# A change to a kernel

A Trainium2 kernel in raw Bass. Each change is traced through the code before it is run; then its result is given, and at the end why.

## The inputs

From the reference program:

~~~python
kernel_name = 'mk_xattn_ffn_d1_seqx_r4_41db5a'
~~~

The reference program's inputs, by name, type and shape:

~~~text
x: float32 [8, 256, 256]
ctx_1024: float32 [8, 120, 256]
mask_SxS2_bk1: bool [256, 120]
mask_BxS2_bf0: bool [8, 120]
L0_xattn_Wq: float32 [256, 256]
L0_xattn_bq: float32 [256]
L0_xattn_Wk: float32 [256, 256]
L0_xattn_bk: float32 [256]
L0_xattn_Wv: float32 [256, 256]
L0_xattn_bv: float32 [256]
L0_xattn_Wo: float32 [256, 256]
L0_xattn_bo: float32 [256]
L0_ffn_router_w: float32 [256, 8]
L0_ffn_router_b: float32 [8]
L0_ffn_expert_w: float32 [8, 256, 256]
L0_ffn_expert_b: float32 [8, 256]
~~~

## The kernel

This version passes the check below. Parts that the changes do not touch are left out, as marked.

~~~python
from contextlib import ExitStack
import concourse.bass as bass
from concourse import mybir
F32 = mybir.dt.float32
F32R = mybir.dt.float32r
BF16 = mybir.dt.bfloat16
U8 = mybir.dt.uint8
U32 = mybir.dt.uint32
I32 = mybir.dt.int32
ALU = mybir.AluOpType
ACT = mybir.ActivationFunctionType
AX_X = mybir.AxisListType.X
P = 128
BIG = float(2 ** 100)
EPS = 1e-5
def xattn_moe_kernel(nc, x, ctx_in, attn_mask, key_mask, Wq, Wk, Wv, Wo, bq_bk, bv, bo,
                     router_w, router_b, expert_w, expert_b, out):
    B, T, D = x.shape
    S = key_mask.shape[0] - 8
    E = router_w.shape[1]
    H = 16
    DK = D // H
    SCALE = 1.0 / float(DK) ** 0.5
    KC = D // P
    TH = T // P
    G = 4
    NQ = H // G
    NP = TH * 2
# ... lines 29 to 48 stand in the diff
            return es.enter_context(nc.sbuf_tensor(name, shape, dt))
        def sem(name):
            return es.enter_context(nc.semaphore(name))
        identf = sb("identf", [P, P])
# ... lines 53 to 58 left out
        mhalf = sb("mhalf", [P, TH])
        w_nat = sb("w_nat", [P, 4, KC, D])
        e_nat = sb("e_nat", [P, E, D])
        eH = sb("eH", [P, KC, E, D], F32R)
        eL = sb("eL", [P, KC, E, D], F32R)
# ... lines 64 to 68 left out
        eb = sb("eb", [E, D])
# ... lines 70 to 73 left out
        xr = sb("xr", [P, NT, CW])
# ... lines 75 to 94 left out
        ou = sb("ou", [P, H // G, T])
        rd = sb("rd", [P, TH, H])
        on = sb("on", [P, TH, D])
# ... lines 98 to 118 stand in the diff
        trin = sb("trin", [P, E, E])
        sbk = sb("sbk", [P, E])
# ... lines 121 to 139 stand in the diff
        lg = sb("lg", [P, TH, E])
        mx8 = sb("mx8", [P, TH, 8])
        ix8 = sb("ix8", [P, TH, 8], U32)
        ixf = sb("ixf", [P, TH])
# ... lines 144 to 151 stand in the diff
        RT = ps[6]
        RTk = RT[:, :].rearrange("p (k t) -> p k t", k=KC)
        TRk = TR[:, :].rearrange("p (k t) -> p k t", k=KC)
        PJk = PJ[:, :].rearrange("p (k t) -> p k t", k=KC)
        OVg = OV[:, :].rearrange("p (g t) -> p g t", g=2)
# ... lines 157 to 182 stand in the diff
            return slice(TH * b, TH * b + TH)
        @block.sync
        def _(sp):
# ... lines 186 to 195 left out
            sp.dma_start(rb_b[:, :], router_b.partition_broadcast(P)).then_inc(s("d_bias"), 16)
            sp.dma_start(eb[:, :], expert_b).then_inc(s("d_bias"), 16)
            sp.dma_start(r_nat[:, :, :], router_w.rearrange("(k p) e -> p k e", p=P)).then_inc(s("d_bias"), 16)
            for b in range(2, B):
# ... lines 200 to 207 stand in the diff
            sp.wait_ge(s("v_eb"), 1)
            sp.dma_start(bias_d.rearrange("n e d -> e n d"), ebs[:, :, :].bitcast(F32)).then_inc(s("d_ebs"), 16)
# ... lines 210 to 233 stand in the diff
            pool.memset(identf[:, :], 0.0).then_inc(c, 1)
# ... lines 235 to 251 left out
            pool.affine_select(out=sel[:, :, :], in_=sel[:, :, :], compare_op=ALU.not_equal, fill=1.0,
                               base=0, pattern=[[-1, M0], [0, S]], channel_multiplier=1).then_inc(c, 1)
            def late_constants():
                n = s("c_late")
                pool.iota(iota8[:, :], pattern=[[1, E]], base=0, channel_multiplier=0,
                          allow_small_or_imprecise_dtypes=True).then_inc(n, 1)
                pool.memset(utri[:, :], 1.0).then_inc(n, 1)
                pool.memset(tri8[:, :, :], 1.0).then_inc(n, 1)
# ... lines 260 to 275 stand in the diff
                                   base=0, pattern=[[1, E], [-1, E]], channel_multiplier=0).then_inc(n, 1)
            def rsqrt1(b):
                pool.wait_ge(s("v_ve1"), b + 1)
                if b >= 1:
                    pool.wait_ge(s("v_xn"), b)
                pool.tensor_tensor(rs1[:, :], ve1[:, :], mhalf[:, :], ALU.pow).then_inc(s("g_r1"), 1)
            def add_bo(b):
                if b == 0:
                    pool.wait_ge(s("d_bias"), 16 * 5)
                pool.wait_ge(s("v_xn"), b + 1)
                pool.tensor_tensor(xr[:, tiles(b), 0:D], xr[:, tiles(b), 0:D], bo_b[:, :].unsqueeze(1).to_broadcast([P, TH, D]),
# ... lines 287 to 300 stand in the diff
                pool.indirect_dma_start(out_rows, bass.IndirectOffsetOnAxis(
                    ap=hb[:, j % HR, C_ID:C_ID + 1].bitcast(U32), axis=0), ob[:, j % HR, :], None,
                    bounds_check=B * T - 1, oob_is_err=False).then_inc(s(f"d_o{j % HR}"), 16)
# ... lines 304 to 306 left out
                pool.tensor_copy(eH[:, k, e0:e0 + 2, :], e_nat[:, e0:e0 + 2, :]).then_inc(s("g_eH"), 1)
# ... lines 308 to 314 left out
            for i in ITER:
                A, C = i + 2, i - 1
                if i == -1:
                    late_constants()
                if A + 1 < B:
                    rsqrt1(A + 1)
# ... lines 321 to 346 stand in the diff
        RTb = RT[:, 0:KC * T // 2].bitcast(BF16).rearrange("p (c t) -> p c t", c=KC)
        @block.tensor
        def _(pe):
            def three(out_ap, l, r):
                n = 0
                for k in range(KC):
                    for a, c in ((l[0], r[0]), (l[0], r[1]), (l[1], r[0])):
                        n += 1
                        t = pe.matmul(out_ap, a(k), c(k), start=(n == 1), stop=(n == 3 * KC))
                return t
            def turn4(bank, src):
                for k in range(KC):
                    for h in range(TH):
                        t = pe.transpose(bank[:, k, h * P:(h + 1) * P], src(h, k), identf[:, :])
                return t
# ... lines 362 to 439 left out
            def c_out_turn(b):
                pe.wait_ge(s("a_ov"), 2 * b + 2)
                for h, bank in enumerate((TR, PJ)):
                    if h == 0:
                        read("v_va", b + 3)
                    else:
                        read("v_x1", b - 1)
                        read("v_qL", b + 2)
                    for g in range(H // G):
                        t = pe.transpose(bank[:, g * P:(g + 1) * P], ou[:, g, h * P:(h + 1) * P], identf[:, :])
                    t.then_inc(s("p_ot"), 1)
            def c_norm_turn(b):
                pe.wait_ge(s("v_on"), TH * (b + 1))
                turn4(TRk, lambda h, k: on[:, h, k * P:(k + 1) * P]).then_inc(s("p_on"), 1)
            def c_project(b):
                pe.wait_ge(s("a_oT"), b + 1)
                if b == 0:
                    pe.wait_ge(s("d_w3"), 16)
                for h in range(TH):
                    t = full(PJk[:, h, :], lambda k: oT[:, k, h * P:(h + 1) * P], lambda k: w_nat[:, 3, k, :])
# ... lines 460 to 477 stand in the diff
            def r_ranks(b):
                pe.wait_ge(s("v_oh"), b + 1)
                if b >= 1:
                    pe.wait_ge(s("v_slot"), b)
# ... lines 482 to 526 stand in the diff
                    if m >= 2:
                        pe.wait_ge(s("v_by"), m - 1)
                    prod = PROD[m % 2].rearrange("p (o d) -> p o d", o=1)
                    pe.matmul(prod, oner[:, :], ebp[:, bass.ds(e, 1), :], start=True, stop=False)
                    for k in range(KC):
                        pe.matmul(prod, bH[:, m % 3, k, :], eH[:, k, bass.ds(e, 1), :], start=False, stop=False)
# ... lines 533 to 557 stand in the diff
            def keep_warm(n):
# ... lines 559 to 569 left out
            for i in ITER:
                A, M, C, R = i + 2, i + 1, i - 1, i - 2
                isA, isM, isS, isC, isR = (0 <= n < B for n in (A, M, i, C, R))
                for f in range(NF):
                    if f == 0:
                        if isS:
                            st(i, 0)
                        if i == -1:
                            mx(M, 0)
                            read("v_va", M)
                            a_keys(A)
# ... lines 581 to 589 stand in the diff
                            mx(M, 0)
                    if f == 3:
# ... lines 592 to 603 stand in the diff
                                pe.wait_ge(s("v_on"), TH * C + 2)
                            read("v_qL", M)
                            a_x_turn(A)
                    if f == 4:
                        if isS:
                            st(i, 1)
                        if i == -1:
# ... lines 611 to 625 stand in the diff
                    if f == 6:
# ... lines 627 to 675 stand in the diff
                    if b or e:
                        act.wait_ge(s("p_pv"), NQ * b + 2 * e - 1 + r // 2)
                    act.activation(pr[:, r, :, :], SC[r][0:S, :], ACT.Exp, scale=SCALE).then_inc(s("a_exp"), 1)
# ... lines 679 to 701 left out
            def gate_exp(b):
                act.wait_ge(s("v_lc"), b + 1)
                act.activation(le[:, :, :], lc[:, :, :], ACT.Exp).then_inc(s("a_le"), 1)
            def norm_high(b):
                act.wait_ge(s("p_on"), b + 1)
                if b >= 1:
                    act.wait_ge(s("p_op"), b)
                act.activation(oT[:, :, :], TR[:, :], ACT.Copy).then_inc(s("a_oT"), 1)
            def hidden_high(b):
                act.wait_ge(s("p_hT"), b + 1)
# ... lines 712 to 734 stand in the diff
                act.activation(kpf[:, :], kp8[:, :], ACT.Copy, scale=-BIG).then_inc(s("a_mk"), 1)
                act.wait_ge(s("a_mk"), 2)
                mask_table(0)
            def mask_table(b):
                act.activation(tT[:, b, :, :], amf[:, :].unsqueeze(1).to_broadcast([P, KC, T]), ACT.Identity,
                               bias=kpf[:, b:b + 1]).then_inc(s("a_tT"), 1)
# ... lines 741 to 770 left out
            for i in ITER:
                A, M, C, R = i + 2, i + 1, i - 1, i - 2
                isA, isM, isS, isC, isR = (0 <= n < B for n in (A, M, i, C, R))
                for f in range(NF):
# ... lines 775 to 788 stand in the diff
                            keys_masked_high(A)
# ... lines 790 to 796 stand in the diff
                        if i == -1:
# ... lines 798 to 803 left out
                    if f == 5:
                        if isR:
                            gate_exp(R)
                        if isC:
                            norm_high(C)
# ... lines 809 to 816 stand in the diff
                            max_copy(M)
# ... lines 818 to 821 left out
                        if A + 1 < B:
# ... lines 823 to 832 stand in the diff
            def link(ins):
                cnt[0] += 1
                ins.then_inc(s("dve"), 1)
                v.wait_ge(s("dve"), cnt[0])
# ... lines 837 to 892 left out
            def route_logits(b):
# ... lines 894 to 903 left out
                link(i)
                link(v.tensor_scalar(ixf[:, :], ix8[:, :, 0], float(E - 1), None, ALU.min))
# ... lines 906 to 936 stand in the diff
                link(v.tensor_tensor(trin[:, :, :], tri8[:, :, :], nblk[:, :].unsqueeze(1).to_broadcast([P, E, E]), ALU.mult))
                link(v.tensor_reduce(sbk[:, :], trin[:, :, :], AX_X, ALU.add))
# ... lines 939 to 953 stand in the diff
                for r in range(NP):
                    v.wait_ge(s("p_mx"), 2 * NP * b + NP * h + r + 1)
# ... lines 956 to 958 left out
            def normalise(b):
# ... lines 960 to 969 left out
            def residual(b):
                v.wait_ge(s("p_op"), b + 1)
                v.wait_ge(s("g_xbo"), b + 1)
                v.tensor_tensor(xr[:, tiles(b), 0:D], xr[:, tiles(b), 0:D], PJk, ALU.add).then_inc(s("v_x1"), 1)
                v.wait_ge(s("v_x1"), b + 1)
                if b >= 1:
                    v.wait_ge(s("g_r2"), b)
# ... lines 977 to 1014 stand in the diff
            ln1_apply(0)
            v.wait_ge(s("d_bqk"), 16)
# ... lines 1017 to 1022 left out
            for i in ITER:
                A, M, C, R = i + 2, i + 1, i - 1, i - 2
                isA, isM, isS, isC, isR = (0 <= n < B for n in (A, M, i, C, R))
                for f in range(NF):
                    if f == 0:
                        if i == -1:
                            maxima(M, 0)
# ... lines 1030 to 1067 stand in the diff
                    if f == 6:
# ... lines 1069 to 1075 stand in the diff
                        if A + 1 < B:
# ... lines 1077 to 1097 stand in the diff
def _layouts(np, inputs):
    i = {n.replace("L0_xattn_", "").replace("L0_ffn_", ""): np.asarray(a) for n, a in inputs.items()}
    D, H = i["Wq"].shape[0], 16
    DK = D // H
# ... lines 1102 to 1104 left out
    B, S = ctx.shape[1:]
# ... lines 1106 to 1132 left out
~~~

## The check

Each version is built for the chip and then run in the instruction-level simulator with its race detector on. The run must end, and the outputs must be finite and agree with the reference within bounds. A version can fail by a data race, a semaphore race, a deadlock, NaN or inf, wrong values, a read of memory that it has not written, or a refusal by the build. The simulator fills memory that was never written with NaN and refuses most reads of bytes that still belong to an earlier tile.

## Change 1, to the kernel above

~~~diff
--- before.py
+++ after.py
@@ -29,20 +29,20 @@
     NF = 8
     NT = B * TH
     M0 = 8
-    SB = B - 2
-    NS = SB * TH
-    NB = NS + E - 1
+    FB = (0, 5, B)
+    NSP = [(FB[p + 1] - FB[p]) * TH for p in range(2)]
+    NBP = [n + E - 1 for n in NSP]
+    NB = sum(NBP)
     EP = E // 2
-    NU = TH * EP
     HR = 8
-    CW = D + 4
-    C_RS, C_NB, C_GATE, C_ID = D, D + 1, D + 2, D + 3
+    CW = 2 * D + 2
+    C_HN, C_GATE, C_ID = D, 2 * D, 2 * D + 1
+    NS = max(NSP)
     CAPR = P + NS * P
     U0 = CAPR // P
-    EARLY = 6
     es = ExitStack()
     bias_d = nc.dram_tensor("expert_bias_parts", [2, E, D], F32).ap()
-    rows_d = nc.dram_tensor("rows_by_expert", [E * CAPR, CW], F32).ap()
+    rows_d = [nc.dram_tensor(f"rows_by_expert_{p}", [E * CAPR, CW], F32).ap() for p in range(2)]
     out_rows = out.rearrange("b t d -> (b t) d")
     with es:
         def sb(name, shape, dt=F32):
@@ -98,21 +98,19 @@
         oT = sb("oT", [P, KC, T])
         st2 = sb("st2", [P, TH, 6])
         mv2 = sb("mv2", [P, TH, 2])
-        rs2 = sb("rs2", [P, TH])
+        rs2 = sb("rs2", [P, NT])
+        nb2 = sb("nb2", [P, NT])
         ve2 = sb("ve2", [P, TH])
-        hn = sb("hn", [P, TH, D])
         hT = sb("hT", [P, KC, T])
-        hH = sb("hH", [P, B - SB, KC, T], F32R)
-        hL = sb("hL", [P, B - SB, KC, T], F32R)
         utri = sb("utri", [P, P], BF16)
         onesb = sb("onesb", [P, P], BF16)
         tri8 = sb("tri8", [P, E, E])
         j128 = sb("j128", [P, E, NS])
-        jblk = sb("jblk", [P, NB])
-        jrow = sb("jrow", [P, NB])
+        jblk = sb("jblk", [P, NBP[0]])
+        jrow = sb("jrow", [P, NBP[0]])
         zer = sb("zer", [P, CW])
         oh = sb("oh", [P, NT, E], BF16)
-        cum = sb("cum", [P, NS + 1, E], BF16)
+        cum = sb("cum", [P, NT + 2, E], BF16)
         tot = sb("tot", [P, E])
         cmpn = sb("cmpn", [P, E, NS])
         nblk = sb("nblk", [P, E])
@@ -121,19 +119,18 @@
         endb = sb("endb", [P, E])
         first = sb("first", [P, E])
         rk = sb("rk", [P, TH, E])
-        slot = sb("slot", [P, NS], U32)
-        done = sb("done", [P, NB, E + 1])
-        mine = sb("mine", [P, NB, E])
-        place = sb("place", [P, NB, E])
-        bef = sb("bef", [P, NB])
+        slot = sb("slot", [P, NT], U32)
+        done = sb("done", [P, NBP[0], E + 1])
+        mine = sb("mine", [P, NBP[0], E])
+        place = sb("place", [P, NBP[0], E])
+        bef = sb("bef", [P, NBP[0]])
         be = sb("be", [P, NB], I32)
         ra = sb("ra", [P, NB], I32)
         hb = sb("hb", [P, HR, CW])
-        hnb = sb("hnb", [P, 2, D])
         ob = e_nat[:, 0:HR, :]
         ebs = sb("ebs", [E, 2, D], F32R)
-        ebp = sb("ebp", [33, E, D], F32R)
-        oner = sb("oner", [33, P], F32R)
+        ebp = sb("ebp", [P, E, D], F32R)
+        oner = sb("oner", [P, P], F32R)
         warm = sb("warm", [P, 512], BF16)
         bH = sb("bH", [P, 3, KC, P], F32R)
         bL = sb("bL", [P, 3, KC, P], F32R)
@@ -144,8 +141,6 @@
         lc = sb("lc", [P, TH, E])
         le = sb("le", [P, TH, E])
         sm = sb("sm", [P, TH])
-        dsp = sb("dsp", [P, 2, TH, E])
-        dT = sb("dT", [E, T])
         ps = [es.enter_context(nc.psum_tensor(f"ps{i}", [P, 512], F32)) for i in range(8)]
         TR, PJ, OV = ps[0], ps[1], ps[7]
         SC = ps[2:6]
@@ -157,26 +152,28 @@
         def tile_row(r):
             return slice(32 * r, 32 * r + 32)
         NCONST = 12
-        NLATE = 13
+        NLATE = 15
         S_ = {}
         def s(name):
             if name not in S_:
                 S_[name] = sem(name)
             return S_[name]
-        for n in ("d_w0 d_w1 d_w2 d_w3 d_e d_bqk d_mk d_bias d_z d_c0 d_c1 d_out d_sc d_ebs d_ebp "
-                  "c_pool c_late c_warm c_dve p_dn v_dn a_T a_dT g_eH g_e a_mk a_kbH a_kbL "
-                  "g_r1 g_r2 p_xT p_q p_k p_v p_st p_pv p_mx p_T p_ot p_on p_op p_hT p_lg p_dT p_bs "
-                  "a_tT a_xT a_qH a_kH a_exp a_oT a_hT a_hH a_hn a_le "
-                  "v_ve1 v_xn v_qL v_kL v_va v_mx v_on v_x1 v_ve2 v_nb v_hL v_lc v_oh v_dsp v_acc "
-                  "a_ov g_xbo p_rk v_slot v_be a_eb v_eb a_hb p_bT a_bH v_bL p_by v_by "
+        for n in ("d_w0 d_w1 d_w2 d_w3 d_e d_bqk d_mk d_bias d_z0 d_z1 d_c0 d_c1 d_sc d_ebs d_ebp "
+                  "c_pool c_late c_warm c_dve a_T g_eH g_e a_mk a_kbH a_kbL "
+                  "g_r1 g_r2 p_xT p_q p_k p_v p_st p_pv p_mx p_T p_ot p_on p_op p_hT p_lg "
+                  "a_tT a_xT a_qH a_kH a_exp a_oT a_hT a_hn a_le "
+                  "v_ve1 v_xn v_qL v_kL v_va v_mx v_on v_x1 v_ve2 v_nb v_lc v_oh "
+                  "a_ov g_xbo p_rk v_slot v_be a_eb v_eb p_bT a_bH v_bL p_by v_by "
                   "dve").split() + [f"d_x{b}" for b in range(B)] + [f"d_hb{i}" for i in range(HR)] + [f"d_o{i}" for i in range(HR)]:
             s(n)
         block = es.enter_context(nc.Block())
-        ITER = range(-1, B + 2)
-        UB = [(OV, PJ)[n % 2] for n in range(NU)] + [(OV, PJ, TR)[n % 3] for n in range(NU)]
-        def unit(u):
-            b, n = SB + u // NU, u % NU
-            return b, n // TH, n % TH, UB[u]
+        ITER = range(-1, B)
+        def phase(b):
+            return int(b >= FB[1])
+        def phase_of_block(j):
+            return int(j >= NBP[0])
+        def place_in_cum(t):
+            return t + phase(t // TH)
         TURN = [SC[0][:, 0:D], SC[1][:, 0:D]]
         PROD = [SC[2][:, 0:D], SC[3][:, 0:D]]
         def tiles(b):
@@ -200,8 +197,8 @@
                 load(b)
             sp.dma_start(e_nat[:, :, :], expert_w.rearrange("e (k p) d -> k p e d", p=P)[0]).then_inc(s("d_e"), 16)
             sp.wait_ge(s("c_dve"), 2)
-            sp.dma_start(rows_d.rearrange("(e r) d -> r e d", e=E)[0:P],
-                         zer[:, :].unsqueeze(1).to_broadcast([P, E, CW])).then_inc(s("d_z"), 16)
+            zeros = zer[:, :].unsqueeze(1).to_broadcast([P, E, CW])
+            sp.dma_start(rows_d[0].rearrange("(e r) d -> r e d", e=E)[0:P], zeros).then_inc(s("d_z0"), 16)
             sp.wait_ge(s("g_e"), EP)
             sp.dma_start(e_nat[:, :, :], expert_w.rearrange("e (k p) d -> k p e d", p=P)[1]).then_inc(s("d_e"), 16)
             sp.wait_ge(s("a_eb"), 1)
@@ -210,24 +207,23 @@
             sp.wait_ge(s("d_ebs"), 16)
             sp.wait_ge(s("c_late"), NLATE)
             for n in range(2):
-                sp.dma_start(ebp[32 * n:32 * n + 1, :, :].bitcast(F32), bias_d[n:n + 1]).then_inc(s("d_ebp"), 16)
+                sp.dma_start(ebp[n:n + 1, :, :].bitcast(F32), bias_d[n:n + 1]).then_inc(s("d_ebp"), 16)
+            sp.dma_start(rows_d[1].rearrange("(e r) d -> r e d", e=E)[0:P], zeros).then_inc(s("d_z1"), 16)
             def load_block(j):
+                p = int(j >= NBP[0])
                 if j >= HR:
                     sp.wait_ge(s(f"d_o{j % HR}"), 16 * (j // HR))
                 row = sp.value_load(ra[0:1, j:j + 1], min_val=0, max_val=E * CAPR - P)
-                sp.dma_start(hb[:, j % HR, :], rows_d[bass.ds(row, P), :]).then_inc(s(f"d_hb{j % HR}"), 16)
+                sp.dma_start(hb[:, j % HR, :], rows_d[p][bass.ds(row, P), :]).then_inc(s(f"d_hb{j % HR}"), 16)
             sp.wait_ge(s("g_e"), KC * EP)
-            sp.wait_ge(s("v_be"), 2)
-            sp.wait_ge(s("d_z"), 16)
-            sp.wait_ge(s("d_sc"), 16 * NS)
-            for j in range(NB):
-                load_block(j)
-            for t in range(NS, NT):
-                sp.wait_ge(s("v_dn"), (t // TH - SB) * NU + (EP - 1) * TH + t % TH + 1)
-                sp.dma_start(out[t // TH, (t % TH) * P:(t % TH + 1) * P, :], xr[:, t, 0:D]).then_inc(s("d_out"), 16)
+            for p in range(2):
+                sp.wait_ge(s("v_be"), 2 * p + 1)
+                sp.wait_ge(s(f"d_z{p}"), 16)
+                sp.wait_ge(s("d_sc"), 16 * TH * FB[p + 1])
+                for j in range(NBP[p]):
+                    load_block(NBP[0] * p + j)
             for i in range(HR):
                 sp.wait_ge(s(f"d_o{i}"), 16 * len([j for j in range(NB) if j % HR == i]))
-            sp.wait_ge(s("d_out"), 16 * (NT - NS))
         @block.gpsimd
         def _(pool):
             c = s("c_pool")
@@ -260,16 +256,18 @@
                 pool.memset(onesb[:, :], 1.0).then_inc(n, 1)
                 pool.iota(j128[:, :, :], pattern=[[CAPR, E], [P, NS]], base=P, channel_multiplier=0,
                           allow_small_or_imprecise_dtypes=True).then_inc(n, 1)
-                pool.iota(jrow[:, :], pattern=[[P, NB]], base=0, channel_multiplier=0,
+                pool.iota(jrow[:, :], pattern=[[P, NBP[0]]], base=0, channel_multiplier=0,
                           allow_small_or_imprecise_dtypes=True).then_inc(n, 1)
-                pool.iota(jblk[:, :], pattern=[[1, NB]], base=0, channel_multiplier=0,
+                pool.iota(jblk[:, :], pattern=[[1, NBP[0]]], base=0, channel_multiplier=0,
                           allow_small_or_imprecise_dtypes=True).then_inc(n, 1)
-                pool.iota(cum[:, 0, :], pattern=[[U0, E]], base=1, channel_multiplier=0,
-                          allow_small_or_imprecise_dtypes=True).then_inc(n, 1)
+                for p in range(2):
+                    pool.iota(cum[:, TH * FB[p] + p, :], pattern=[[U0, E]], base=1, channel_multiplier=0,
+                              allow_small_or_imprecise_dtypes=True).then_inc(n, 1)
                 pool.iota(xr[:, :, C_ID].bitcast(I32), pattern=[[P, NT]], base=0, channel_multiplier=1).then_inc(n, 1)
-                pool.memset(oner[:, :].bitcast(F32), 1.0).then_inc(n, 1)
+                pool.memset(oner[:, :].bitcast(F32), 0.0).then_inc(n, 1)
                 pool.memset(ebp[:, :, :].bitcast(F32), 0.0).then_inc(n, 1)
-                pool.wait_ge(n, NLATE - 2)
+                pool.wait_ge(n, NLATE - 3)
+                pool.memset(oner[0:2, :].bitcast(F32), 1.0).then_inc(n, 1)
                 pool.affine_select(out=utri[:, :], in_=utri[:, :], compare_op=ALU.is_gt, fill=0.0,
                                    base=0, pattern=[[1, P]], channel_multiplier=-1).then_inc(n, 1)
                 pool.affine_select(out=tri8[:, :, :], in_=tri8[:, :, :], compare_op=ALU.is_gt, fill=0.0,
@@ -287,14 +285,15 @@
                                    ALU.add).then_inc(s("g_xbo"), 1)
             def rsqrt2(b):
                 pool.wait_ge(s("v_ve2"), b + 1)
-                pool.tensor_tensor(xr[:, tiles(b), C_RS], ve2[:, :], mhalf[:, :], ALU.pow).then_inc(s("g_r2"), 1)
+                pool.tensor_tensor(rs2[:, tiles(b)], ve2[:, :], mhalf[:, :], ALU.pow).then_inc(s("g_r2"), 1)
             def scatter(b):
-                if b == 0:
-                    pool.wait_ge(s("d_z"), 16)
+                p = phase(b)
+                if b == FB[p]:
+                    pool.wait_ge(s(f"d_z{p}"), 16)
                     pool.wait_ge(s("c_late"), NLATE)
                 pool.wait_ge(s("v_slot"), b + 1)
                 for t in range(TH * b, TH * b + TH):
-                    pool.indirect_dma_start(rows_d, bass.IndirectOffsetOnAxis(ap=slot[:, t:t + 1], axis=0),
+                    pool.indirect_dma_start(rows_d[p], bass.IndirectOffsetOnAxis(ap=slot[:, t:t + 1], axis=0),
                                             xr[:, t, :], None).then_inc(s("d_sc"), 16)
             def store_block(j):
                 pool.wait_ge(s("v_by"), j + 1)
@@ -321,26 +320,21 @@
                     add_bo(A + 1)
                 for n in {-1: [0, 1], 0: [2, 3], 1: [4], 2: [5], 3: [6], 4: [7]}.get(i, []):
                     split_experts(n)
-                if i == B:
-                    for j in range(EARLY):
-                        store_block(j)
-                if 0 <= i - 2 < SB:
+                if 0 <= i - 2:
                     scatter(i - 2)
                 if 0 <= C < B:
                     rsqrt2(C)
-            for j in range(EARLY, NB):
+            store_block(0)
+            store_block(1)
+            rsqrt2(B - 1)
+            for j in range(2, 6):
                 store_block(j)
-        STEPS = {B: [[], [0], [1], [2], [3, 4], [5], [6, 7], [8]],
-                 B + 1: [[9, 10], [11], [12], [13], [14, 15], [16], [17, 18], [19, 20]]}
-        DENSE = {B: [[], [], [], [], [], [], [], [0]],
-                 B + 1: [[], [1], [2], [3], [4], [5], [6], [7]]}
-        SUMS = {B + 1: [[0], [], [1], [2], [3], [4], [5], [6]]}
-        LOADS = {B: [[], [0, 1], [2], [3, 4], [5], [6], [7, 8], [9, 10]],
-                 B + 1: [[11], [12, 13], [14], [15, 16], [17], [18], [], []]}
-        def at(table, i, f):
-            return table[i][f] if i in table else []
-        def left(table, n):
-            return range(max(sum(table[B + 1], [])) + 1, n)
+            scatter(B - 2)
+            for j in range(6, 9):
+                store_block(j)
+            scatter(B - 1)
+            for j in range(9, NB):
+                store_block(j)
         RT_LG = RT[:, 256:256 + TH * E].rearrange("p (h e) -> p h e", h=TH)
         RT_RK = RT[:, 272:272 + TH * E].rearrange("p (h e) -> p h e", h=TH)
         RT_TOT = RT[:, 288:288 + E]
@@ -460,18 +454,16 @@
                 t.then_inc(s("p_op"), 1)
             def c_hidden_turn(b):
                 pe.wait_ge(s("a_hn"), b + 1)
-                turn4(TRk, lambda h, k: hn[:, h, k * P:(k + 1) * P]).then_inc(s("p_hT"), 1)
+                turn4(TRk, lambda h, k: xr[:, TH * b + h, C_HN + k * P:C_HN + (k + 1) * P]).then_inc(s("p_hT"), 1)
             def c_logits(b):
                 pe.wait_ge(s("a_hT"), b + 1)
                 if b == 0:
                     pe.wait_ge(s("d_bias"), 16 * 5)
                 if b >= 1:
                     pe.wait_ge(s("v_lc"), b)
-                    pe.wait_ge(s("v_slot"), min(b, SB))
-                if b == SB:
+                    pe.wait_ge(s("v_slot"), b)
+                if b == FB[1]:
                     pe.wait_ge(s("v_be"), 2)
-                if b > SB:
-                    pe.wait_ge(s("v_acc"), b - SB)
                 for h in range(TH):
                     t = full(RT_LG[:, h, :], lambda k: hT[:, k, h * P:(h + 1) * P], lambda k: r_nat[:, k, :])
                 t.then_inc(s("p_lg"), 1)
@@ -482,45 +474,31 @@
                 for h in range(TH):
                     t = TH * b + h
                     pe.matmul(RT_RK[:, h, :], utri[:, :], oh[:, t, :], start=True, stop=False)
-                    m = pe.matmul(RT_RK[:, h, :], onesb[:, :], cum[:, t, :], start=False, stop=True)
-                if b == SB - 1:
-                    m = pe.matmul(RT_TOT, onesb[:, :], cum[:, NS, :], start=True, stop=True)
+                    m = pe.matmul(RT_RK[:, h, :], onesb[:, :], cum[:, place_in_cum(t), :], start=False, stop=True)
+                if b + 1 in FB:
+                    m = pe.matmul(RT_TOT, onesb[:, :], cum[:, place_in_cum(t) + 1, :], start=True, stop=True)
                 m.then_inc(s("p_rk"), 1)
-            def r_gates_turn(b):
-                pe.wait_ge(s("v_dsp"), b - SB + 1)
-                if b > SB:
-                    pe.wait_ge(s("v_acc"), b - SB)
-                for h in range(TH):
-                    t = pe.transpose(RT[0:E, h * P:(h + 1) * P], dsp[:, b % 2, h, :], identf[:, :])
-                t.then_inc(s("p_dT"), 1)
-            def r_bias(b):
-                pe.wait_ge(s("a_dT"), b - SB + 1)
-                for h in range(TH):
-                    t = pe.matmul(RTk[:, h, :], dT[:, h * P:(h + 1) * P], eb[:, :], start=True, stop=True)
-                t.then_inc(s("p_bs"), 1)
             experts = {}
-            def load_experts(js):
-                for j in js:
-                    if j == 0:
-                        pe.wait_ge(s("v_be"), 1)
-                    if j < NB:
-                        experts[j] = pe.value_load(be[0:1, j:j + 1], min_val=0, max_val=E - 1)
             def block_step(j):
                 if j < NB:
-                    pe.wait_ge(s("a_hb"), j + 1)
+                    if j in (0, NBP[0]):
+                        pe.wait_ge(s("v_be"), 2 * phase_of_block(j) + 2)
+                    experts[j] = pe.value_load(be[0:1, j:j + 1], min_val=0, max_val=E - 1)
+                    pe.wait_ge(s(f"d_hb{j % HR}"), 16 * (j // HR + 1))
                     if j == 0:
                         pe.wait_ge(s("v_mx"), 2 * NP * B)
+                        pe.wait_ge(s("a_exp"), 2 * NP * B)
                     if j >= 2:
                         pe.wait_ge(s("v_bL"), j - 1)
                     for k in range(KC):
-                        t = pe.transpose(TURN[j % 2][:, k * P:(k + 1) * P], hnb[:, j % 2, k * P:(k + 1) * P], identf[:, :])
+                        t = pe.transpose(TURN[j % 2][:, k * P:(k + 1) * P],
+                                         hb[:, j % HR, C_HN + k * P:C_HN + (k + 1) * P], identf[:, :])
                     t.then_inc(s("p_bT"), 1)
                 if j >= 2:
                     m = j - 2
                     e = experts.pop(m)
                     pe.wait_ge(s("v_bL"), m + 1)
                     if m == 0:
-                        pe.wait_ge(s("a_exp"), 2 * NQ * B)
                         pe.wait_ge(s("d_ebp"), 32)
                         pe.wait_ge(s("c_late"), NLATE)
                         pe.wait_ge(s("g_e"), KC * EP)
@@ -533,25 +511,6 @@
                         pe.matmul(prod, bH[:, m % 3, k, :], eL[:, k, bass.ds(e, 1), :], start=False, stop=False)
                         t = pe.matmul(prod, bL[:, m % 3, k, :], eH[:, k, bass.ds(e, 1), :], start=False, stop=(k == KC - 1))
                     t.then_inc(s("p_by"), 1)
-            def dense_unit(u):
-                b, p, h, bank = unit(u)
-                if u == 0:
-                    pe.wait_ge(s("g_e"), KC * EP)
-                if u % NU == 0:
-                    pe.wait_ge(s("v_hL"), b - SB + 1)
-                if u == 0:
-                    pe.wait_ge(s("a_ov"), 2 * B)
-                if bank is PJ:
-                    pe.wait_ge(s("v_x1"), B)
-                if bank is TR:
-                    pe.wait_ge(s("v_hL"), B - SB)
-                before = [w for w in range(u) if UB[w] is bank]
-                if before:
-                    pe.wait_ge(s("v_dn"), before[-1] + 1)
-                hi, lo = hH[:, b - SB, :, :], hL[:, b - SB, :, :]
-                three(bank[:, :].rearrange("p (e d) -> p e d", e=2),
-                      (lambda k: hi[:, k, h * P:(h + 1) * P], lambda k: lo[:, k, h * P:(h + 1) * P]),
-                      (lambda k: eH[:, k, 2 * p:2 * p + 2, :], lambda k: eL[:, k, 2 * p:2 * p + 2, :])).then_inc(s("p_dn"), 1)
             def read(name, b, per=1):
                 if 0 <= b < B:
                     pe.wait_ge(s(name), per * (b + 1))
@@ -581,9 +540,7 @@
                     if f == 1:
                         if isA and i >= 0:
                             a_values(A)
-                        if R == SB - 1:
-                            c_hidden_turn(R)
-                        elif isC:
+                        if isC:
                             c_out_turn(C)
                     if f == 2:
                         if isM and i >= 0:
@@ -592,12 +549,8 @@
                         if isS:
                             pv(i, 0)
                             pv(i, 1)
-                        if R == SB - 1:
-                            c_logits(R)
-                            c_out_turn(C)
-                        elif isR:
-                            if isC:
-                                pe.wait_ge(s("v_on"), TH * C + 1)
+                        if isR:
+                            pe.wait_ge(s("v_on"), TH * C + 1)
                             c_hidden_turn(R)
                         if isA:
                             if isC:
@@ -611,15 +564,11 @@
                             mx(M, 1)
                             a_values(A)
                     if f == 5:
-                        if R == SB - 1:
-                            r_ranks(R)
                         if isC:
                             if isR:
                                 pe.wait_ge(s("a_hT"), R + 1)
-                                if R >= SB:
-                                    pe.wait_ge(s("v_hL"), R - SB + 1)
                             c_norm_turn(C)
-                        if isR and R != SB - 1:
+                        if isR:
                             c_logits(R)
                         if isA:
                             a_queries(A)
@@ -627,49 +576,50 @@
                         if isM and i >= 0:
                             mx(M, 1)
                     if f == 7:
-                        if isR and R < SB - 1:
+                        if isR:
                             r_ranks(R)
-                        if isR and R >= SB:
-                            r_gates_turn(R)
                         if isS:
                             pv(i, 2)
                             pv(i, 3)
                         if isC:
                             read("v_qL", A)
                             c_project(C)
-                        if isR and R >= SB:
-                            r_bias(R)
                         if isM:
-                            if R < SB:
-                                read("v_slot", R)
+                            read("v_slot", R)
                             turn_max(M)
                         if A + 1 < B:
                             read("v_va", A)
                             a_keys(A + 1)
-                    for u in at(DENSE, i, f):
-                        dense_unit(u)
-                    load_experts(at(LOADS, i, f))
-                    for j in at(STEPS, i, f):
-                        block_step(j)
-            for j in left(STEPS, NB + 2):
+            c_out_turn(B - 1)
+            block_step(0)
+            block_step(1)
+            c_norm_turn(B - 1)
+            block_step(2)
+            c_project(B - 1)
+            block_step(3)
+            c_hidden_turn(B - 2)
+            block_step(4)
+            c_logits(B - 2)
+            block_step(5)
+            block_step(6)
+            pe.wait_ge(s("a_hT"), B - 1)
+            c_hidden_turn(B - 1)
+            r_ranks(B - 2)
+            block_step(7)
+            c_logits(B - 1)
+            block_step(8)
+            block_step(9)
+            block_step(10)
+            r_ranks(B - 1)
+            for j in range(11, NB + 2):
                 block_step(j)
-            for u in left(DENSE, 2 * NU):
-                dense_unit(u)
         @block.scalar
         def _(act):
-            def block_part(j):
-                if j < NB:
-                    act.wait_ge(s(f"d_hb{j % HR}"), 16 * (j // HR + 1))
-                    if j >= 2:
-                        act.wait_ge(s("p_bT"), j - 1)
-                    act.activation(hnb[:, j % 2, :], hb[:, j % HR, 0:D], ACT.Identity, scale=hb[:, j % HR, C_RS:C_RS + 1],
-                                   bias=hb[:, j % HR, C_NB:C_NB + 1]).then_inc(s("a_hb"), 1)
-                if 1 <= j <= NB:
-                    m = j - 1
-                    act.wait_ge(s("p_bT"), m + 1)
-                    if m >= 3:
-                        act.wait_ge(s("p_by"), m - 2)
-                    act.activation(bH[:, m % 3, :, :], TURN[m % 2], ACT.Copy).then_inc(s("a_bH"), 1)
+            def block_high(m):
+                act.wait_ge(s("p_bT"), m + 1)
+                if m >= 3:
+                    act.wait_ge(s("p_by"), m - 2)
+                act.activation(bH[:, m % 3, :, :], TURN[m % 2], ACT.Copy).then_inc(s("a_bH"), 1)
             def exp(b, e):
                 for r in range(NP):
                     act.wait_ge(s("p_st"), 2 * NP * b + NP * e + r + 1)
@@ -712,23 +662,16 @@
                 if b >= 1:
                     act.wait_ge(s("p_lg"), b)
                 act.activation(hT[:, :, :], TR[:, :], ACT.Copy).then_inc(s("a_hT"), 1)
-                if b >= SB:
-                    act.activation(hH[:, b - SB, :, :], TR[:, :], ACT.Copy).then_inc(s("a_hH"), 1)
             def max_copy(b):
                 act.wait_ge(s("p_T"), b + 1)
                 act.activation(tT[0:M0, b, :, :], RTb[0:M0], ACT.Copy).then_inc(s("a_T"), 1)
             def hidden(b):
                 act.wait_ge(s("v_nb"), b + 1)
-                if b >= 1:
-                    act.wait_ge(s("p_hT"), b)
                 for h in range(TH):
                     t = TH * b + h
-                    a = act.activation(hn[:, h, :], xr[:, t, 0:D], ACT.Identity, scale=xr[:, t, C_RS:C_RS + 1],
-                                       bias=xr[:, t, C_NB:C_NB + 1])
+                    a = act.activation(xr[:, t, C_HN:C_HN + D], xr[:, t, 0:D], ACT.Identity, scale=rs2[:, t:t + 1],
+                                       bias=nb2[:, t:t + 1])
                 a.then_inc(s("a_hn"), 1)
-            def gates_copy(b):
-                act.wait_ge(s("p_dT"), b - SB + 1)
-                act.activation(dT[:, :], RT[0:E, 0:T], ACT.Copy).then_inc(s("a_dT"), 1)
             def masks():
                 act.wait_ge(s("d_mk"), 32)
                 act.activation(amf[:, :], am8[:, :], ACT.Copy, scale=-BIG).then_inc(s("a_mk"), 1)
@@ -775,14 +718,10 @@
                     if f == 0:
                         if i == -1:
                             keys_high(A)
-                        if R == SB - 1:
-                            hidden(R)
                         if isS:
                             exp(i, 0)
                     if f == 1:
-                        if R == SB - 1:
-                            hidden_high(R)
-                        elif isR:
+                        if isR:
                             hidden(R)
                     if f == 2:
                         if isA and i >= 0:
@@ -790,7 +729,7 @@
                     if f == 3:
                         if isS:
                             out_copy(i, 0)
-                        if isR and R != SB - 1:
+                        if isR:
                             hidden_high(R)
                         if isA:
                             x_high(A)
@@ -809,8 +748,6 @@
                         if isA:
                             queries_high(A)
                     if f == 7:
-                        if isR and R >= SB:
-                            gates_copy(R)
                         if isS:
                             out_copy(i, 1)
                         if i == -1:
@@ -823,10 +760,24 @@
                             keys_high(A + 1)
                         if i == 0:
                             split_expert_bias()
-                    for j in at(STEPS, i, f):
-                        block_part(j)
-            for j in left(STEPS, NB + 3):
-                block_part(j)
+            block_high(0)
+            block_high(1)
+            norm_high(B - 1)
+            hidden(B - 2)
+            block_high(2)
+            block_high(3)
+            hidden_high(B - 2)
+            block_high(4)
+            hidden(B - 1)
+            block_high(5)
+            gate_exp(B - 2)
+            block_high(6)
+            hidden_high(B - 1)
+            block_high(7)
+            block_high(8)
+            gate_exp(B - 1)
+            for j in range(9, NB):
+                block_high(j)
         @block.vector
         def _(v):
             cnt = [0]
@@ -906,31 +857,26 @@
             def route_choice(b):
                 for h in range(TH):
                     i = v.tensor_scalar(oh[:, TH * b + h, :], iota8[:, :], ixf[:, h:h + 1], None, ALU.is_equal)
-                if b < SB:
-                    link(i)
-                    for h in range(TH):
-                        t = TH * b + h
-                        i = v.tensor_tensor(cum[:, t + 1, :], cum[:, t, :], oh[:, t, :], ALU.add)
-                        if h == 0:
-                            link(i)
+                link(i)
+                for h in range(TH):
+                    t = TH * b + h
+                    c = place_in_cum(t)
+                    i = v.tensor_tensor(cum[:, c + 1, :], cum[:, c, :], oh[:, t, :], ALU.add)
+                    if h == 0:
+                        link(i)
                 i.then_inc(s("v_oh"), 1)
                 v.wait_ge(s("a_le"), b + 1)
                 link(v.tensor_reduce(sm[:, :], le[:, :, :], AX_X, ALU.add))
-                i = v.reciprocal(xr[:, tiles(b), C_GATE], sm[:, :])
-                if b >= SB:
-                    link(i)
-                    for h in range(TH):
-                        i = v.tensor_scalar(dsp[:, b % 2, h, :], oh[:, TH * b + h, :],
-                                            xr[:, TH * b + h, C_GATE:C_GATE + 1], None, ALU.mult)
-                    i.then_inc(s("v_dsp"), 1)
+                v.reciprocal(xr[:, tiles(b), C_GATE], sm[:, :])
             def slots(b):
                 v.wait_ge(s("p_rk"), b + 1)
                 link(v.tensor_tensor(rk[:, :, :], RT_RK, oh[:, tiles(b), :], ALU.mult))
                 v.tensor_reduce(slot[:, tiles(b)], rk[:, :, :], AX_X, ALU.max).then_inc(s("v_slot"), 1)
-            def add_bias(b):
-                v.wait_ge(s("p_bs"), b - SB + 1)
-                v.tensor_tensor(xr[:, tiles(b), 0:D], xr[:, tiles(b), 0:D], RTk, ALU.add).then_inc(s("v_acc"), 1)
-            def blocks():
+            def blocks(p):
+                n, j0 = NBP[p], NBP[0] * p
+                if p == 0:
+                    v.wait_ge(s("p_T"), B)
+                dn, mn, pl = done[:, 0:n, :], mine[:, 0:n, :], place[:, 0:n, :]
                 link(v.tensor_copy(tot[:, :], RT_TOT))
                 link(v.tensor_tensor(cmpn[:, :, :], tot[:, :].unsqueeze(2).to_broadcast([P, E, NS]), j128[:, :, :], ALU.is_gt))
                 link(v.tensor_reduce(nblk[:, :], cmpn[:, :, :], AX_X, ALU.add))
@@ -939,15 +885,15 @@
                 link(v.tensor_tensor(endb[:, :], sbk[:, :], nblk[:, :], ALU.add))
                 v.scalar_tensor_tensor(out=first[:, :], in0=endb[:, :], scalar=-float(P), in1=tot[:, :],
                                        op0=ALU.mult, op1=ALU.add)
-                link(v.tensor_tensor(done[:, :, 1:E + 1], endb[:, :].unsqueeze(1).to_broadcast([P, NB, E]),
-                                     jblk[:, :].unsqueeze(2).to_broadcast([P, NB, E]), ALU.is_le))
-                v.tensor_tensor(mine[:, :, :], done[:, :, 0:E], done[:, :, 1:E + 1], ALU.subtract)
-                link(v.tensor_tensor(place[:, :, :], first[:, :].unsqueeze(1).to_broadcast([P, NB, E]),
-                                     jrow[:, :].unsqueeze(2).to_broadcast([P, NB, E]), ALU.add))
-                link(v.tensor_tensor(place[:, :, :], place[:, :, :], mine[:, :, :], ALU.mult))
-                v.tensor_reduce(ra[:, :], place[:, :, :], AX_X, ALU.max).then_inc(s("v_be"), 1)
-                link(v.tensor_reduce(bef[:, :], done[:, :, 1:E + 1], AX_X, ALU.add))
-                v.tensor_scalar(be[:, :], bef[:, :], float(E - 1), None, ALU.min).then_inc(s("v_be"), 1)
+                link(v.tensor_tensor(dn[:, :, 1:E + 1], endb[:, :].unsqueeze(1).to_broadcast([P, n, E]),
+                                     jblk[:, 0:n].unsqueeze(2).to_broadcast([P, n, E]), ALU.is_le))
+                v.tensor_tensor(mn, dn[:, :, 0:E], dn[:, :, 1:E + 1], ALU.subtract)
+                link(v.tensor_tensor(pl, first[:, :].unsqueeze(1).to_broadcast([P, n, E]),
+                                     jrow[:, 0:n].unsqueeze(2).to_broadcast([P, n, E]), ALU.add))
+                link(v.tensor_tensor(pl, pl, mn, ALU.mult))
+                v.tensor_reduce(ra[:, j0:j0 + n], pl, AX_X, ALU.max).then_inc(s("v_be"), 1)
+                link(v.tensor_reduce(bef[:, 0:n], dn[:, :, 1:E + 1], AX_X, ALU.add))
+                v.tensor_scalar(be[:, j0:j0 + n], bef[:, 0:n], float(E - 1), None, ALU.min).then_inc(s("v_be"), 1)
             def maxima(b, h):
                 if h == 0 and b >= 2:
                     v.wait_ge(s("p_T"), b - 1)
@@ -977,38 +923,25 @@
                 ln_stats(lambda h: xr[:, TH * b + h, 0:D], st2, mv2, ve2, "v_ve2")
             def hidden_offset(b):
                 v.wait_ge(s("g_r2"), b + 1)
-                v.scalar_tensor_tensor(out=xr[:, tiles(b), C_NB], in0=mv2[:, :, 0], scalar=-1.0,
-                                       in1=xr[:, tiles(b), C_RS], op0=ALU.mult, op1=ALU.mult).then_inc(s("v_nb"), 1)
-            def hidden_low(b):
-                v.wait_ge(s("a_hH"), b - SB + 1)
-                v.tensor_tensor(hL[:, b - SB, :, :], TRk, hH[:, b - SB, :, :].bitcast(F32), ALU.subtract).then_inc(s("v_hL"), 1)
-            def block_part(j):
-                if 1 <= j <= NB:
-                    m = j - 1
-                    v.wait_ge(s("a_bH"), m + 1)
-                    if m >= 3:
-                        v.wait_ge(s("p_by"), m - 2)
-                    v.tensor_tensor(bL[:, m % 3, :, :], TURN[m % 2].rearrange("p (k t) -> p k t", k=KC),
-                                    bH[:, m % 3, :, :].bitcast(F32), ALU.subtract).then_inc(s("v_bL"), 1)
-                if j >= 3:
-                    m = j - 3
-                    v.wait_ge(s("p_by"), m + 1)
-                    if m >= HR:
-                        v.wait_ge(s(f"d_o{m % HR}"), 16 * (m // HR))
-                    v.scalar_tensor_tensor(out=ob[:, m % HR, :], in0=PROD[m % 2], scalar=hb[:, m % HR, C_GATE:C_GATE + 1],
-                                           in1=hb[:, m % HR, 0:D], op0=ALU.mult, op1=ALU.add).then_inc(s("v_by"), 1)
-            def dense_part(u):
-                b, p, h, bank = unit(u)
-                v.wait_ge(s("v_dsp"), b - SB + 1)
-                v.wait_ge(s("p_dn"), u + 1)
-                for e in range(2):
-                    i = v.scalar_tensor_tensor(out=xr[:, TH * b + h, 0:D], in0=bank[:, e * D:(e + 1) * D],
-                                               scalar=dsp[:, b % 2, h, 2 * p + e:2 * p + e + 1],
-                                               in1=xr[:, TH * b + h, 0:D], op0=ALU.mult, op1=ALU.add)
-                    if e == 0:
-                        link(i)
-                i.then_inc(s("v_dn"), 1)
-                v.wait_ge(s("v_dn"), u + 1)
+                v.scalar_tensor_tensor(out=nb2[:, tiles(b)], in0=mv2[:, :, 0], scalar=-1.0, in1=rs2[:, tiles(b)],
+                                       op0=ALU.mult, op1=ALU.mult).then_inc(s("v_nb"), 1)
+            def block_low(m):
+                v.wait_ge(s("a_bH"), m + 1)
+                if m >= 3:
+                    v.wait_ge(s("p_by"), m - 2)
+                v.tensor_tensor(bL[:, m % 3, :, :], TURN[m % 2].rearrange("p (k t) -> p k t", k=KC),
+                                bH[:, m % 3, :, :].bitcast(F32), ALU.subtract).then_inc(s("v_bL"), 1)
+            def block_out(m):
+                v.wait_ge(s("p_by"), m + 1)
+                if m >= HR:
+                    v.wait_ge(s(f"d_o{m % HR}"), 16 * (m // HR))
+                v.scalar_tensor_tensor(out=ob[:, m % HR, :], in0=PROD[m % 2], scalar=hb[:, m % HR, C_GATE:C_GATE + 1],
+                                       in1=hb[:, m % HR, 0:D], op0=ALU.mult, op1=ALU.add).then_inc(s("v_by"), 1)
+            def block_step(j):
+                if j < NB:
+                    block_low(j)
+                if j >= 2:
+                    block_out(j - 2)
             ln1_stats(0)
             v.wait_ge(s("c_pool"), NCONST)
             v.tensor_reduce(ind[:, :], ind8[:, :].rearrange("p (r e) -> p e r", e=2), AX_X, ALU.add).then_inc(s("c_dve"), 1)
@@ -1030,38 +963,30 @@
                             keys_low(A)
                         if isR:
                             hidden_offset(R)
+                        if i == B - 1:
+                            blocks(0)
                     if f == 1:
                         if isA and i >= 0:
                             values(A)
-                        if isC and R != SB - 1:
+                        if isC:
                             normalise(C)
                     if f == 2:
                         if isM and i >= 0:
                             maxima(M, 0)
-                    if f == 3:
-                        if R == SB - 1:
-                            route_logits(R)
-                            normalise(C)
-                            route_choice(R)
                     if f == 4:
                         if i == -1:
                             maxima(M, 1)
                             values(A)
-                        if isR and R >= SB:
-                            hidden_low(R)
                         if A + 1 < B:
                             ln1_stats(A + 1)
                     if f == 5:
-                        if R == SB - 1:
-                            slots(R)
-                            blocks()
-                        elif isR:
+                        if isR:
                             if R == 0:
                                 v.wait_ge(s("c_late"), NLATE)
                             route_logits(R)
                         if A + 1 < B:
                             ln1_apply(A + 1)
-                        if isR and R != SB - 1:
+                        if isR:
                             route_choice(R)
                         if isA:
                             queries_low(A)
@@ -1069,7 +994,7 @@
                         if isM and i >= 0:
                             maxima(M, 1)
                     if f == 7:
-                        if isR and R < SB - 1:
+                        if isR:
                             slots(R)
                         if isC:
                             residual(C)
@@ -1077,21 +1002,34 @@
                             keys_low(A + 1)
                         if isM:
                             empty_rows(M)
-                        if isR and R >= SB:
-                            add_bias(R)
-                            v.wait_ge(s("v_acc"), R - SB + 1)
                         if i == 0:
                             v.wait_ge(s("a_eb"), 1)
                             v.tensor_tensor(ebs[:, 1, :], eb[:, :], ebs[:, 0, :].bitcast(F32),
                                             ALU.subtract).then_inc(s("v_eb"), 1)
-                    for u in at(SUMS, i, f):
-                        dense_part(u)
-                    for j in at(STEPS, i, f):
-                        block_part(j)
-            for j in left(STEPS, NB + 3):
-                block_part(j)
-            for u in left(SUMS, 2 * NU):
-                dense_part(u)
+            hidden_offset(B - 2)
+            normalise(B - 1)
+            block_step(0)
+            block_step(1)
+            block_step(2)
+            residual(B - 1)
+            block_step(3)
+            block_step(4)
+            hidden_offset(B - 1)
+            route_logits(B - 2)
+            block_step(5)
+            route_choice(B - 2)
+            block_step(6)
+            slots(B - 2)
+            block_step(7)
+            route_logits(B - 1)
+            block_step(8)
+            route_choice(B - 1)
+            block_step(9)
+            block_step(10)
+            slots(B - 1)
+            blocks(1)
+            for j in range(11, NB + 2):
+                block_step(j)
 _OUTS = [((8, 256, 256), 'float32')]
 def _tiles(a):
     return a.reshape(a.shape[0] // P, P, -1).transpose(1, 0, 2)
~~~

### Trace

1. The diff, in order.
 - Constants: `FB = (0, 5, B)`. With B=8, TH=2, E=8, D=256 this gives NSP=[10,6], NBP=[17,13], NB=30, CW=514, NS=10, CAPR=1408, U0=11. `rows_d` becomes two DRAM tensors.
 - SBUF: `hn`, `hH`, `hL`, `hnb`, `dsp`, `dT` go. `nb2` comes, `rs2` grows, `cum` gets 18 rows, `ebp` and `oner` get 128 partitions.
 - Semaphores: `d_z` splits into `d_z0`/`d_z1`. `d_out` and the dense ones go. `d_sc` stays single. NLATE=15.
 - SP: two zero fills and two load phases, with waits on `v_be`, `d_z{p}` and `d_sc`.
 - Pool: two `cum` seeds, `oner` built in two steps, scatter per phase, a new tail.
 - PE: dense path gone; transposes read `xr` and `hb` at C_HN; RT_TOT is written twice; straight-line tail.
 - ACT: `hidden` writes into `xr`; `block_high`; new tail.
 - DVE: `blocks(p)`, `block_low`, `block_out`, new tail.

2. Space. `xr` grows by 16,256 bytes per partition, `hb` by 8,128 and `zer` by 1,016. The removed buffers give back about 13,400. The net is near 12 KiB; the total cannot be formed from the printed lines. `ebp` gains only partitions: the allocator already reserved its bytes on all 128.

3. Late constants. Does the count match NLATE? iota8, utri, tri8, onesb, j128, jrow, jblk, two `cum` seeds, the id iota, `oner` and `ebp` make 12. `pool.wait_ge(n, NLATE - 3)` waits for 12. The memset of `oner[0:2]` and two affine_selects bring 15. SP writes `ebp[0]` and `ebp[1]` only after `c_late` 15, so the zeros cannot overwrite the bias. K=128 with ones on rows 0 and 1 adds exactly the two bias parts.

4. Routing arithmetic. The seed is 1+11e on each of 128 partitions, which sums to 128+1408e. The largest `cum` value is 78+10=88, exact in bf16. Phase 0 uses rows 0..10 (`place_in_cum(9)+1`=10) and phase 1 starts at row 11 (2*5+1), the second seed, ending at row 17 of 18. The highest slot is 1408e+128+1279=1408e+1407, inside the expert's rows. Blocks number at most 10+7=17 and 6+7=13. The values hold.

5. RT_TOT. `r_ranks(4)` writes it at i=6, f=7. `blocks(0)` reads it at i=7, f=0 after `p_T` reaches 8, so `turn_max(7)` has finished writing RT. `c_logits(5)` waits `v_be` 2. ACT's `max_copy(7)` may still be reading RT while DVE reads RT_TOT, and no printed wait orders these two readers; `empty_rows` is left out. The Trainium skill's PSUM page counts two readers of one bank and quadrant as a collision, so this is a possible fault, dependent on timing and on a hidden line.

6. Does the scatter read finished `xr` columns? `scatter` waits `v_slot`, and at the first batch of each phase also `d_z{p}` and `c_late`. The chain backwards is `p_rk`, `v_oh`, `p_lg`, `a_hT`, `p_hT`, `a_hn`, so C_HN has been written. C_GATE is written by DVE before `slots`. C_ID is covered by `c_late`.

7. Can the tail deadlock?
 - PE `c_out_turn(7)` needs `v_x1` 7, from `residual(6)` at i=7, f=7. DVE `hidden_offset(6)` needs `g_r2` 7, from the Pool loop at i=7.
 - DVE `block_step(2)` needs `a_bH` 3. ACT first does `norm_high(7)` (PE `c_norm_turn(7)`, from `v_on` 16) and `hidden(6)` (`v_nb` 7). Both precede it.
 - Pool stores 0 and 1 need `v_by` 2, given by DVE step 3; then `rsqrt2(7)` follows `residual(7)`, and DVE `hidden_offset(7)` comes after step 4.
 - PE `c_hidden_turn(7)` needs `a_hn` 8, from ACT after `block_high(4)`. `r_ranks(6)` needs `v_oh` 7, which DVE gives after step 5.
 - PE step 8 needs block 8 loaded, so `d_o0` 16, from store 0. Step 10 needs store 2, with `v_by` 3.
 - `scatter(7)` follows store 8, needing `v_by` 9 from DVE step 10, which precedes `slots(7)`. Block 17 waits `v_be` 4 and all scatters.
 No cycle appears.

8. PSUM in the tail. Step 0 waits `v_mx` and `a_exp` (2*4*8=64) before writing SC[0]. `c_hidden_turn(6)` writes TR after `a_oT` 8, and `c_hidden_turn(7)` after `a_hT` 7. `c_project(7)` writes PJ after `v_on`. These close.

9. The scatter semaphore. Which increments can meet SP's wait? The line is `sp.wait_ge(s("d_sc"), 16 * TH * FB[p + 1])`: 160 for phase 0, 256 for phase 1. All sixteen indirect DMAs add 16 to `d_sc`. Scatters 0..4 give 160. `scatter(5)` is issued in the Pool loop at i=7 (R=5) after `v_slot` 6 and `d_z1`. Pool never waits on `d_sc`. Is `scatter(5)` held behind SP's wait by another path? `v_slot` 6 comes from `slots(5)`, `r_ranks(5)`, `c_logits(5)` and `v_be` 2, none of which depends on SP passing the `d_sc` wait. PE's use of `d_hb0` begins only after its loop. So DMAs 11 and 12 can add to `d_sc` while SP is still waiting for 160.

10. Does queue order save it? All scatters leave from GpSimd, but the skill's DMA page says completion is not ordered between DMAs, and that two DMAs in flight on one semaphore let later engine completions fill the count before an earlier transfer lands. Then 160 could be met with part of `scatter(4)` unlanded, and `load_block` would read those `rows_d[0]` rows. The removed wait was `16 * NS` with only NS scatters, a total that no other increment could meet. The final 256 is still such a total; 160 is not.

11. Weighing. Arithmetic, late constants and tail waits hold. The `d_sc` threshold inside a running count can be met by different increments regardless of the actual timing, and a detector of orderings should report it; the reader-reader meeting in RT ranks below. The forecast is a semaphore race on `d_sc`, with a residual chance that the simulator takes one queue's DMAs as ordered.

Verdict before the run: it fails with a semaphore race (chance of passing: 27 in 100).

### Result

The version failed with a data race.

~~~text
PsumBankConflict: PSUM bank conflict (core 0): DVE READ(ps6) and the earlier Activation READ(ps6) both use PSUM bank 6, partitions 0-31, and nothing orders them: the earlier instruction is Activation instruction #192 and engine DVE is only synchronized with Activation instructions through #190.
Prior Instruction I-4039 : ACT Activation wait:S[p_T]>=8 out=[dt.bfloat16@tT_set+3584:[[4096, 8], [1, 512]]] in=[dt.bfloat16@ps6_set:[[1024, 8], [1, 512]], 0, 1, 0] func=ActivationFunctionType.Copy  update:S[a_T]++1
Current Instruction I-4847 : DVE TensorCopy wait:S[p_T]>=8 out=[dt.float32@tot_set:[[8, 128], [1, 8]]] in=[dt.float32@ps6_set+288:[[512, 128], [1, 8]]]  update:S[dve]++1
~~~

## Trying a fix

Step 5 found it: DVE #I-4847, reading RT_TOT from ps6, shares `p_T` 8 with Activation #192, `max_copy(7)`. The repair waits for that reader's own `a_T` at 8. Steps 9 and 10 leave another uncounted finisher, so `d_sc` splits by phase.

~~~diff
--- before.py
+++ after.py
@@ -159,5 +159,5 @@
                 S_[name] = sem(name)
             return S_[name]
-        for n in ("d_w0 d_w1 d_w2 d_w3 d_e d_bqk d_mk d_bias d_z0 d_z1 d_c0 d_c1 d_sc d_ebs d_ebp "
+        for n in ("d_w0 d_w1 d_w2 d_w3 d_e d_bqk d_mk d_bias d_z0 d_z1 d_c0 d_c1 d_sc0 d_sc1 d_ebs d_ebp "
                   "c_pool c_late c_warm c_dve a_T g_eH g_e a_mk a_kbH a_kbL "
                   "g_r1 g_r2 p_xT p_q p_k p_v p_st p_pv p_mx p_T p_ot p_on p_op p_hT p_lg "
@@ -220,5 +220,5 @@
                 sp.wait_ge(s("v_be"), 2 * p + 1)
                 sp.wait_ge(s(f"d_z{p}"), 16)
-                sp.wait_ge(s("d_sc"), 16 * TH * FB[p + 1])
+                sp.wait_ge(s(f"d_sc{p}"), 16 * NSP[p])
                 for j in range(NBP[p]):
                     load_block(NBP[0] * p + j)
@@ -295,5 +295,5 @@
                 for t in range(TH * b, TH * b + TH):
                     pool.indirect_dma_start(rows_d[p], bass.IndirectOffsetOnAxis(ap=slot[:, t:t + 1], axis=0),
-                                            xr[:, t, :], None).then_inc(s("d_sc"), 16)
+                                            xr[:, t, :], None).then_inc(s(f"d_sc{p}"), 16)
             def store_block(j):
                 pool.wait_ge(s("v_by"), j + 1)
@@ -876,5 +876,5 @@
                 n, j0 = NBP[p], NBP[0] * p
                 if p == 0:
-                    v.wait_ge(s("p_T"), B)
+                    v.wait_ge(s("a_T"), B)
                 dn, mn, pl = done[:, 0:n, :], mine[:, 0:n, :], place[:, 0:n, :]
                 link(v.tensor_copy(tot[:, :], RT_TOT))
~~~

`max_copy(7)` stands before iteration 7 on Activation and depends on nothing in `blocks(0)`, so `a_T` reaches 8 without a cycle and also implies `p_T` 8. The scatter waits become full totals, 160 and 96, which no other DMA can meet; one more semaphore is used. A further fault in the new tail or in left-out lines could still show, but the printed waits there close, so a pass is likely. Chance of passing: 83 in 100.

The patched version passed the check.

The run confirms that the wait on `a_T` orders the ps6 readers and that the whole patch passes; it was not run on a chip. The patch cures the fault. `blocks(0)` gives up its overlap with `max_copy(7)`, which was the fault, and keeps its new place. The `d_sc` split was not tested alone, so neither the race nor the need for that hunk is proven by the runs.

## Why change 1 failed

The deciding rule comes from the Trainium skill's PSUM page: two engines may not use one bank and quadrant at the same time, two reads included. That page measured error status 1004 and mostly wrong data for colliding readers, so a chip run that overlapped them would be harmed.

Before the change, `blocks()` ran at `f == 5`, after `route_choice(5)` had waited for `a_le` 6. That count comes from `gate_exp(5)`, later on ACT's queue than `max_copy(7)`.

The trace in hindsight. The failure lies in step 11, which ranked the exact pair of step 5 below `d_sc`. Step 5 called the fault "dependent on timing and on a hidden line", and its PSUM rule was not carried into the verdict. The checker objects to missing order, not to an observed overlap. The printed lines `act.wait_ge(s("p_T"), b + 1)` and `v.wait_ge(s("p_T"), B)` show one event releasing both engines.

DVE also reaches `blocks(0)` before it can issue `slots(5)`, which `scatter(5)` needs. So the bank conflict comes ahead of the increments that step 9 feared, and step 11 ranked first the fault that could only come later.

Steps 9 and 10 remain sound. An increment that a wait did not count is safe if it is ordered after the wait or after the counted increments, and those of `scatter(5)` are ordered after neither. The runs neither confirm nor refute that fault. The patched version no longer has it, because each phase waits for the full total of its own semaphore.

To carry over. When a PSUM access moves in a schedule, check that it is ordered, directly or through other waits, before or after every other engine's access to that bank and quadrant, reads included. A wait on the producer alone does not order the readers on different engines against each other.
